# A change to a kernel

A Trainium2 kernel in Tile. Each change is traced through the code before it is run; then its result is given, and at the end why.

## The kernel

This version passes the check below.

~~~python
from contextlib import ExitStack
import concourse.bass as bass
import concourse.tile as tile
from concourse.ap import dram_disjoint_views
from concourse import mybir
from concourse.masks import make_identity
from concourse._compat import with_exitstack
F32 = mybir.dt.float32
U32 = mybir.dt.uint32
BF16 = mybir.dt.bfloat16
AF = mybir.ActivationFunctionType
ALU = mybir.AluOpType
AX = mybir.AxisListType
PSUM = bass.MemoryType.PSUM
DRAM = bass.MemoryType.DRAM
P = 128
TOPK = 4
PER = P - 2
BIG = float(2**23)
@with_exitstack
def kernel_body(
    ctx: ExitStack,
    tc: tile.TileContext,
    x: bass.AP,
    adjT: bass.AP,
    l0_w1: bass.AP,
    l0_b1: bass.AP,
    l0_w2: bass.AP,
    l0_b2: bass.AP,
    l1_w: bass.AP,
    l1_a: bass.AP,
    l2_ws: bass.AP,
    l2_wn: bass.AP,
    l3_k: bass.AP,
    l3_b: bass.AP,
    out: bass.AP,
):
    nc = tc.nc
    N, D = x.shape
    assert D == P
    T = -(-N // P)
    TAIL = N - (T - 1) * P
    KBS = [(k0, min(512, N - k0)) for k0 in range(0, N, 512)]
    NKB = len(KBS)
    GROUPS = [(t, min(t + 4, T)) for t in range(0, T, 4)]
    L0_RES = 5
    TAIL_RES = 6
    def width(t):
        return TAIL if t == T - 1 else P
    def cols(t):
        return slice(t * P, t * P + width(t))
    consts = ctx.enter_context(tc.tile_pool(name="consts", bufs=1))
    keep = ctx.enter_context(tc.tile_pool(name="keep", bufs=1))
    small = ctx.enter_context(tc.tile_pool(name="small", bufs=2))
    lay = ctx.enter_context(tc.tile_pool(name="lay", bufs=1))
    big = ctx.enter_context(tc.tile_pool(name="big", bufs=4))
    dram = ctx.enter_context(tc.tile_pool(name="dram", bufs=1, space=DRAM))
    ps_s = ctx.enter_context(tc.tile_pool(name="ps_s", bufs=2, space=PSUM))
    ps_a = ctx.enter_context(tc.tile_pool(name="ps_a", bufs=1, space=PSUM))
    ident = consts.tile([P, P], F32, name="ident")
    make_identity(nc, ident)
    ones = consts.tile([P, P], F32, name="ones")
    nc.vector.memset(ones, 1.0)
    ln_eps = consts.tile([P, 1], F32, name="ln_eps")
    nc.vector.memset(ln_eps, 1e-5)
    d2_eps = consts.tile([P, 1], F32, name="d2_eps")
    nc.vector.memset(d2_eps, 1e-10)
    xs = keep.tile([P, T, D], F32, name="xs")
    nc.vector.memset(xs[:, T - 1, :], 0.0)
    nc.scalar.dma_start(xs[:, : T - 1, :], x[: (T - 1) * P, :].rearrange("(t p) f -> p t f", p=P))
    nc.scalar.dma_start(xs[:TAIL, T - 1, :], x[(T - 1) * P :, :])
    def load_w(name, w):
        t = consts.tile([P, P], F32, name=name)
        nc.scalar.dma_start(t, w)
        return t
    def load_b(name, b):
        t = consts.tile([P, P], F32, name=name)
        nc.scalar.dma_start(t, bass.AP(tensor=b.tensor, offset=b.offset, ap=[[0, P], [1, P]]))
        return t
    w1, w2 = load_w("w1", l0_w1), load_w("w2", l0_w2)
    wg = load_w("wg", l1_w)
    ws, wn = load_w("ws", l2_ws), load_w("wn", l2_wn)
    w3 = load_w("w3", l3_k)
    b1, b2, b3 = load_b("b1", l0_b1), load_b("b2", l0_b2), load_b("b3", l3_b)
    a_nat = consts.tile([P, 2], F32, name="a_nat")
    with nc.allow_non_contiguous_dma(reason="256 elements"):
        nc.scalar.dma_start(
            a_nat, bass.AP(tensor=l1_a.tensor, offset=l1_a.offset, ap=[[1, P], [P, 2]])
        )
    ident_b = consts.tile([P, P], BF16, name="ident_b")
    nc.vector.tensor_copy(ident_b, ident)
    ones_b = consts.tile([P, P], BF16, name="ones_b")
    nc.vector.memset(ones_b, 1.0)
    node_id = consts.tile([P, T], F32, name="node_id")
    nc.gpsimd.iota(node_id, [[P, T]], base=0, channel_multiplier=1, allow_small_or_imprecise_dtypes=True)
    starts = consts.tile([P, T - 1], F32, name="starts")
    nc.gpsimd.iota(starts, [[PER, T - 1]], base=PER, channel_multiplier=0, allow_small_or_imprecise_dtypes=True)
    zero = consts.tile([P, 2 * T], F32, name="zero")
    nc.vector.memset(zero, 0.0)
    tri = consts.tile([P, P], F32, name="tri")
    nc.gpsimd.affine_select(
        out=tri, in_=ones, pattern=[[-1, P]], compare_op=ALU.is_ge, fill=0.0, base=0, channel_multiplier=1
    )
    pick = ident[:, 0:2]
    one_b = ones_b[:, 0:1]
    order_d = dram.tile([P * T, 2], F32, name="order_d")
    nowhere = consts.tile([P, T, 2], F32, name="nowhere")
    nc.vector.memset(nowhere[:, :, 0:1], 1e6)
    nc.vector.memset(nowhere[:, :, 1:2], -1e5)
    nc.scalar.dma_start(order_d.rearrange("(p t) c -> p t c", t=T), nowhere)
    table = dram.tile([P * T, N + 1], F32, name="table")
    turn = [0]
    def evacuate(dst, src):
        turn[0] ^= 1
        if turn[0]:
            nc.vector.tensor_copy(dst, src)
        else:
            nc.scalar.copy(dst, src)
    def pin(ins):
        return tc.keep_in_program_order(ins)
    def acc(b):
        return ps_a.tile([P, 512], F32, name=f"acc{b}")
    def span(g):
        return slice(GROUPS[g][0] * P, min(GROUPS[g][1] * P, N))
    def layernorm_relu(dst, g):
        t0, t1 = GROUPS[g]
        n = t1 - t0
        st = small.tile([P, 4, 6], F32, name="ln_st")
        mv = small.tile([P, 4, 2], F32, name="ln_mv")
        rs = small.tile([P, 4], F32, name="ln_rs")
        for t in range(t0, t1):
            nc.vector.bn_stats(st[:, t - t0, :], xs[:, t, :])
            nc.vector.bn_aggr(mv[:, t - t0, :], st[:, t - t0, :])
        root = nc.scalar.activation(rs[:, :n], mv[:, :n, 1], AF.Sqrt, bias=ln_eps)
        nc.vector.reciprocal(rs[:, :n], rs[:, :n])
        for t in range(t0, t1):
            nc.vector.tensor_scalar(
                dst[:, t, :],
                xs[:, t, :],
                mv[:, t - t0, 0:1],
                rs[:, t - t0 : t - t0 + 1],
                op0=ALU.subtract,
                op1=ALU.mult,
            )
        nc.scalar.activation(dst[:, t0:t1, :], dst[:, t0:t1, :], AF.Relu)
        return root
    def scale_nodes(dst, src, v, t0, t1):
        nc.vector.tensor_tensor(
            dst[:, t0:t1, :],
            src[:, t0:t1, :],
            v[:, t0:t1, None].to_broadcast([P, t1 - t0, D]),
            ALU.mult,
        )
    def inv_sqrt(name, v):
        r = small.tile([P, T], F32, name=name + "_s")
        nc.scalar.activation(r, v, AF.Sqrt)
        d = keep.tile([P, T], F32, name=name)
        nc.vector.reciprocal(d, r)
        return d
    def transposed(dst, src, g):
        t0, t1 = GROUPS[g]
        p = ps_s.tile([P, 512], F32, name="ps")
        for t in range(t0, t1):
            o = (t - t0) * P
            nc.tensor.transpose(
                p[:, o : o + width(t)], src[: width(t), t, :], ident[: width(t), : width(t)]
            )
        evacuate(dst[:, span(g)], p[:, : span(g).stop - span(g).start])
    def node_product(srcT, w, g, use):
        t0, t1 = GROUPS[g]
        p = ps_s.tile([P, 4, P], F32, name="ps")
        for t in range(t0, t1):
            if w is None:
                nc.tensor.transpose(p[: width(t), t - t0, :], srcT[:, cols(t)], ident)
            else:
                nc.tensor.matmul(
                    p[: width(t), t - t0, :], srcT[:, cols(t)], w, start=True, stop=True
                )
        for t in range(t0, t1):
            use(t, p[: width(t), t - t0, :])
    resident = {}
    pools = {}
    def chunk(i):
        if i in resident:
            return resident[i]
        if i >= T - pools["n"]:
            c = resident[i] = pools["res"].tile([P, N], F32, name=f"res{i}")
        else:
            c = big.tile([P, N + 1], F32, name="chunk", tag="big")
        pin(nc.sync.dma_start(c[: width(i), :N], adjT[i * P : i * P + width(i), :]))
        return c
    def aggregate(y, done, more=None, closed=True):
        out = [acc(b) for b in range(NKB)]
        last = T - pools["n"]
        def product(i, b):
            k0, n = KBS[b]
            w = width(i)
            nc.tensor.matmul(
                out[b][:, :n],
                y[:w, i, :],
                chunk(i)[:w, k0 : k0 + n],
                start=(i == 0),
                stop=(i == T - 1 and closed),
            )
        for i in range(last):
            if more is not None:
                more(i)
            resident[i] = chunk(i)
            for b in range(NKB):
                product(i, b)
            del resident[i]
            if i % 2 and last + i // 2 < T:
                chunk(last + i // 2)
        if more is not None:
            for i in range(last, T):
                more(i)
        for b in range(NKB):
            for i in range(last, T):
                product(i, b)
            if b:
                done(b - 1, out)
        done(NKB - 1, out)
    NG = len(GROUPS)
    degs = keep.tile([P, T], F32, name="degs")
    nc.vector.memset(degs, 1.0)
    l0 = ExitStack()
    res = l0.enter_context(tc.tile_pool(name="l0_res", bufs=1))
    pools.update(res=res, n=L0_RES)
    part = lay.tile([P, N], F32, name="part", tag="U")
    for i in range(T):
        c = chunk(i)
        w = width(i)
        if i == 0:
            nc.vector.tensor_copy(part, c[:, :N])
        else:
            nc.vector.tensor_tensor(part[:w, :], part[:w, :], c[:w, :N], ALU.add)
    pd = ps_s.tile([P, 512], F32, name="ps")
    for t in range(T):
        nc.tensor.matmul(
            pd[: width(t), t : t + 1], part[:, cols(t)], ones[:, :1], start=True, stop=True
        )
    nc.vector.tensor_copy(degs[:, : T - 1], pd[:, : T - 1])
    nc.vector.tensor_copy(degs[:TAIL, T - 1 :], pd[:TAIL, T - 1 : T])
    dinv = inv_sqrt("dinv", degs)
    h0 = lay.tile([P, T, D], F32, name="h0", tag="H")
    for g in range(NG):
        layernorm_relu(h0, g)
    nc.gpsimd.tensor_tensor(xs, xs, b2[:, None, :].to_broadcast([P, T, D]), ALU.add)
    y1 = lay.tile([P, T, D], F32, name="y1", tag="Y")
    for t0, t1 in GROUPS:
        scale_nodes(y1, h0, dinv, t0, t1)
    uT = lay.tile([P, N], F32, name="u1T", tag="U")
    z = lay.tile([P, T, D], F32, name="z", tag="Z")
    zT = lay.tile([P, N], F32, name="zT", tag="T")
    sq = keep.tile([P, T, 1], F32, name="sq")
    parts = res.tile([P, T, 3], BF16, name="parts")
    rest = res.tile([P, T, 2], F32, name="rest")
    sq_rows = res.tile([3, N], BF16, name="sq_rows")
    nc.vector.memset(z[:, T - 1, :], 0.0)
    def make_z(t, p):
        w = width(t)
        nc.vector.scalar_tensor_tensor(
            z[:w, t, :], p, dinv[:w, t : t + 1], b1[:w, :], op0=ALU.mult, op1=ALU.add
        )
    def to_z(g, s1):
        t0, t1 = GROUPS[g]
        k0, n = KBS[g]
        evacuate(uT[:, k0 : k0 + n], s1[g][:, :n])
        node_product(uT, w1, g, make_z)
        zv = z[:, t0:t1, :]
        nc.vector.scalar_tensor_tensor(zv, zv, 0.1, zv, op0=ALU.mult, op1=ALU.max)
        for t in range(t0, t1):
            junk = small.tile([P, D], F32, name="junk")
            nc.scalar.activation(junk, z[:, t, :], AF.Square, accum_out=sq[:, t, :])
        transposed(zT, z, g)
        r0, r1, r2 = sq[:, t0:t1, :], rest[:, t0:t1, 0:1], rest[:, t0:t1, 1:2]
        b0, b1_, b2_ = (parts[:, t0:t1, c : c + 1] for c in range(3))
        nc.vector.tensor_scalar(b0, r0, -0.5, None, op0=ALU.mult)
        nc.vector.scalar_tensor_tensor(r1, r0, -0.5, b0, op0=ALU.mult, op1=ALU.subtract)
        nc.vector.tensor_copy(b1_, r1)
        nc.vector.tensor_tensor(r2, r1, b1_, ALU.subtract)
        nc.vector.tensor_copy(b2_, r2)
        p = ps_s.tile([P, 512], F32, name="ps")
        for t in range(t0, t1):
            o = (t - t0) * P
            w = width(t)
            nc.tensor.matmul(
                p[:3, o : o + w], parts[:w, t, :], ident_b[:w, :w], start=True, stop=True
            )
        evacuate(sq_rows[:, span(g)], p[:3, : span(g).stop - span(g).start])
    aggregate(y1, to_z)
    wgT = consts.tile([P, P], F32, name="wgT")
    wga = consts.tile([P, 2], F32, name="wga")
    rep = consts.tile([P, P], F32, name="rep")
    p = ps_s.tile([P, 512], F32, name="ps")
    pin(nc.tensor.transpose(p[:, :P], wg, ident))
    nc.vector.tensor_copy(wgT, p[:, :P])
    p = ps_s.tile([P, 512], F32, name="ps")
    nc.tensor.matmul(p[:, :2], wgT, a_nat, start=True, stop=True)
    nc.vector.tensor_copy(wga, p[:, :2])
    nc.vector.tensor_scalar(rep, ones, wga[:, 1:2], None, op0=ALU.mult)
    top_v = keep.tile([P, T, 8], F32, name="top_v")
    top_i = keep.tile([P, T, 8], U32, name="top_i")
    strips = []
    nc.vector.memset(top_v[:, T - 1, :], 0.0)
    for t in range(T):
        w = width(t)
        s = big.tile([P, N + 1], F32, name="strip", tag="big")[:, :N]
        zz = [acc(b) for b in range(NKB)]
        for b, (k0, n) in enumerate(KBS):
            mm = nc.tensor.matmul(
                zz[b][:w, :n], zT[:, cols(t)], zT[:, k0 : k0 + n], start=True, stop=False
            )
            if t == 1 and b == 0:
                pin(mm)
        for b, (k0, n) in enumerate(KBS):
            nc.tensor.matmul(
                zz[b][:w, :n], ones_b[:3, :w], sq_rows[:, k0 : k0 + n], start=False, stop=True
            )
            nc.scalar.copy(s[:w, k0 : k0 + n], zz[b][:w, :n])
        strips.append(s)
        nc.vector.max(top_v[:w, t, :], s[:w, :])
        if t < T - 2:
            nc.vector.max_index(top_i[:w, t, :], top_v[:w, t, :], s[:w, :])
    def find_last(t):
        w = width(t)
        pin(nc.vector.max_index(top_i[:w, t, :], top_v[:w, t, :], strips[t][:w, :]))
    sim = keep.tile([P, T, TOPK], F32, name="sim")
    pin(
        nc.vector.scalar_tensor_tensor(
            sim, top_v[:, :, :TOPK], -2.0, sq.to_broadcast([P, T, TOPK]), op0=ALU.mult, op1=ALU.add
        )
    )
    pin(nc.vector.tensor_scalar(sim, sim, 0.0, None, op0=ALU.max))
    nc.scalar.activation(sim, sim, AF.Sqrt, bias=d2_eps)
    nc.scalar.activation(sim, sim, AF.Exp, scale=-0.5)
    find_last(T - 2)
    deg2 = small.tile([P, T, 1], F32, name="deg2")
    pin(nc.vector.tensor_reduce(deg2, sim, AX.X, ALU.add))
    deg2s = small.tile([P, T], F32, name="deg2s")
    pin(nc.vector.tensor_tensor(deg2s, deg2[:, :, 0], degs, ALU.add))
    dinv2 = inv_sqrt("dinv2", deg2s)
    y2 = lay.tile([P, T, D], F32, name="y2", tag="Y")
    ydr = dram.tile([N, D], F32, name="ydr")
    for t0, t1 in ((0, T // 2), (T // 2, T)):
        for t in range(t0, t1):
            if t % 2:
                nc.scalar.mul(y2[:, t, :], h0[:, t, :], dinv2[:, t : t + 1])
            else:
                nc.vector.tensor_scalar(
                    y2[:, t, :], h0[:, t, :], dinv2[:, t : t + 1], None, op0=ALU.mult
                )
        e = min(t1, T - 1)
        nc.scalar.dma_start(
            ydr[t0 * P : e * P, :].rearrange("(t p) f -> p t f", p=P), y2[:, t0:e, :]
        )
    nc.scalar.dma_start(ydr[(T - 1) * P :, :], y2[:TAIL, T - 1, :])
    find_last(T - 1)
    near = lay.tile([P, T, D], F32, name="near", tag="Z")
    def add_near(t, late=False):
        w = width(t)
        for k in range(TOPK):
            g = res.tile([P, D], F32, name="gath", bufs=24)
            nc.gpsimd.indirect_dma_start(
                out=g[:w, :],
                out_offset=None,
                in_=ydr[:, :],
                in_offset=bass.IndirectOffsetOnAxis(ap=top_i[:w, t, k : k + 1], axis=0),
            )
            if k == 0:
                first_term = nc.vector.tensor_scalar(
                    near[:w, t, :], g[:w, :], sim[:w, t, :1], None, op0=ALU.mult
                )
                if late:
                    pin(first_term)
            else:
                nc.vector.scalar_tensor_tensor(
                    near[:w, t, :],
                    g[:w, :],
                    sim[:w, t, k : k + 1],
                    near[:w, t, :],
                    op0=ALU.mult,
                    op1=ALU.add,
                )
    def vec(name, n=T, dt=F32):
        return keep.tile([P, n], dt, name=name)
    u2T = lay.tile([P, N], F32, name="u2T", tag="U")
    h1 = lay.tile([P, T, D], F32, name="h1", tag="H")
    hT = lay.tile([P, N], F32, name="h1T", tag="T")
    row_all = lay.tile([P, N], F32, name="row_all", tag="Y")
    r_nat, c_nat = vec("r_nat"), vec("c_nat")
    nc.vector.memset(r_nat[:, T - 1 :], 0.0)
    nc.vector.memset(c_nat[:, T - 1 :], 0.0)
    r_max = vec("r_max", NG)
    def add_l0(t, p):
        w = width(t)
        nc.vector.scalar_tensor_tensor(
            xs[:w, t, :], p, dinv2[:w, t : t + 1], xs[:w, t, :], op0=ALU.mult, op1=ALU.add
        )
    def to_h1(g, s2):
        t0, t1 = GROUPS[g]
        k0, n = KBS[g]
        for t in range(t0, t1):
            w = width(t)
            o = (t - t0) * P
            mm = nc.tensor.matmul(
                s2[g][:, o : o + w],
                near[:w, t, :],
                ident[:w, :w],
                start=False,
                stop=(t == t1 - 1),
            )
            if t == t0:
                tc.keep_in_program_order(mm)
        evacuate(u2T[:, k0 : k0 + n], s2[g][:, :n])
        node_product(u2T, w2, g, add_l0)
        return layernorm_relu(h1, g)
    def terms(g):
        t0, t1 = GROUPS[g]
        k0, n = KBS[g]
        transposed(hT, h1, g)
        p = ps_s.tile([P, 512], F32, name="ps")
        nc.tensor.matmul(p[:, :n], rep, hT[:, k0 : k0 + n], start=True, stop=True)
        nc.scalar.copy(row_all[:, k0 : k0 + n], p[:, :n])
        p = ps_s.tile([P, 512], F32, name="ps")
        for t in range(t0, t1):
            w = width(t)
            o = t - t0
            nc.tensor.matmul(p[:w, o : o + 1], hT[:, cols(t)], wga[:, 0:1], start=True, stop=True)
        dg = small.tile([P, 512], F32, name="dg")
        for a, e, w in ((t0, min(t1, T - 1), P), (max(t0, T - 1), t1, TAIL)):
            if a >= e:
                continue
            nc.vector.tensor_copy(c_nat[:w, a:e], p[:w, a - t0 : e - t0])
            m = slice(a * P, a * P + (e - a) * w)
            dv = dg[:w, : (e - a) * w].rearrange("p (t k) -> p t k", k=w)
            nc.vector.tensor_tensor(
                dv,
                row_all[:w, m].rearrange("p (t k) -> p t k", k=w),
                ident[:w, None, :w].to_broadcast([w, e - a, w]),
                ALU.mult,
            )
            nc.vector.tensor_reduce(r_nat[:w, a:e], dv, AX.X, ALU.add)
        nc.vector.tensor_reduce(r_max[:, g : g + 1], row_all[:, k0 : k0 + n], AX.X, ALU.max)
    roots = []
    def done_l0(g, s2):
        if g >= NG - 2:
            terms(g - 1)
        roots.append(to_h1(g, s2))
        if 0 < g < NG - 2:
            terms(g - 1)
        for late in {1: (3,), 3: (4,), 4: (5,)}.get(g, ()):
            for t in range(*GROUPS[late]):
                add_near(t, late=True)
    for t in range(GROUPS[2][1]):
        add_near(t)
    aggregate(y2, done_l0, closed=False)
    terms(NG - 1)
    root = roots[-1]
    with tc.issue_after(root.ins):
        tables = nc.scalar.preload_act_table_set("natural_log_exp_and_others")
    l0.close()
    pools.clear()
    resident.clear()
    l1 = ExitStack()
    row = l1.enter_context(tc.tile_pool(name="l1_row", bufs=4))
    flags = l1.enter_context(tc.tile_pool(name="l1_flags", bufs=3))
    spare = l1.enter_context(tc.tile_pool(name="l1_spare", bufs=1))
    def rowtile(name):
        return row.tile([P, N + 1], F32, name=name, tag="row")
    rmax, cmax = vec("rmax", 1), vec("cmax", 1)
    nc.vector.tensor_reduce(rmax, r_max, AX.X, ALU.max)
    c_hi = vec("c_hi", 1)
    nc.vector.tensor_reduce(c_hi, c_nat[:, : T - 1], AX.X, ALU.max)
    nc.vector.tensor_tensor(c_hi[:TAIL], c_hi[:TAIL], c_nat[:TAIL, T - 1 :], ALU.max)
    p = ps_s.tile([P, 512], F32, name="ps")
    nc.tensor.matmul(p[:, :P], c_hi.to_broadcast([P, P]), ident, start=True, stop=True)
    nc.vector.tensor_reduce(cmax, p[:, :P], AX.X, ALU.max)
    cmx = vec("cmx", 1)
    nc.vector.tensor_scalar(cmx, cmax, rmax, -1.0, op0=ALU.add, op1=ALU.mult)
    r_n, c_n = vec("r_n"), vec("c_n")
    nc.vector.tensor_scalar(r_n, r_nat, rmax, None, op0=ALU.subtract)
    nc.vector.tensor_scalar(c_n, c_nat, rmax, None, op0=ALU.add)
    w_n, s_n, sig = vec("w_n"), vec("s_n"), vec("sig")
    c99, hb = vec("c99"), vec("hb")
    nc.vector.tensor_scalar(c99, c_n, 0.99, None, op0=ALU.mult)
    nc.vector.tensor_scalar(hb, c_n, 0.0, -0.495, op0=ALU.max, op1=ALU.mult)
    with tc.issue_after(tables.ins):
        nc.scalar.activation(w_n, r_n, AF.Exp, scale=0.01)
        nc.scalar.activation(s_n, c_n, AF.Exp, scale=0.99)
        last_exp = nc.scalar.activation(sig, hb, AF.Exp)
    sg = lay.tile([P, N], BF16, name="sg", tag="H")
    signs = vec("signs")
    nc.vector.memset(signs[:, T - 1 :], 0.0)
    cnt = [acc(b) for b in range(NKB)]
    tot = [ps_s.tile([P, 512], F32, name="ps") for _ in range(2)]
    for t in range(T):
        w = width(t)
        rt = r_nat[:w, t : t + 1]
        a, e = t * P, t * P + w
        mk = flags.tile([P, N], BF16, name="mask")
        if a:
            nc.vector.tensor_scalar(mk[:w, :a], row_all[:w, :a], rt, None, op0=ALU.is_lt)
        if e < N:
            nc.vector.tensor_scalar(mk[:w, e:], row_all[:w, e:], rt, None, op0=ALU.is_le)
        eq = small.tile([P, P], F32, name="eq")
        nc.vector.scalar_tensor_tensor(
            eq[:w, :w], row_all[:w, a:e], rt, tri[:w, :w], op0=ALU.is_equal, op1=ALU.mult
        )
        nc.vector.scalar_tensor_tensor(
            mk[:w, a:e], row_all[:w, a:e], rt, eq[:w, :w], op0=ALU.is_le, op1=ALU.subtract
        )
        for b, (k0, n) in enumerate(KBS):
            nc.tensor.matmul(
                cnt[b][:1, :n],
                one_b[:w, :],
                mk[:w, k0 : k0 + n],
                start=(t == 0),
                stop=(t == T - 1),
            )
        with tc.issue_after(last_exp.ins):
            nc.scalar.activation(
                sg[:w, :],
                row_all[:w, :],
                AF.Sign,
                bias=c_nat[:w, t : t + 1],
                accum_out=signs[:w, t : t + 1],
            )
        if t % 2:
            c = rowtile("chunk")
        else:
            c = big.tile([P, N + 1], F32, name="chunk", tag="big")
        pin(nc.sync.dma_start(c[:w, :N], adjT[t * P : t * P + w, :]))
        for b, (k0, n) in enumerate(KBS):
            g = 32 * (b % 4)
            nc.tensor.matmul(
                tot[b // 4][g : g + 32, :n],
                w_n[:w, t : t + 1].to_broadcast([w, 32]),
                c[:w, k0 : k0 + n],
                start=(t == 0),
                stop=(t == T - 1),
            )
    cnt_row = lay.tile([P, N], F32, name="cnt_row", tag="U")
    for b, (k0, n) in enumerate(KBS):
        evacuate(cnt_row[:1, k0 : k0 + n], cnt[b][:1, :n])
    cn = acc(0)
    for t in range(T):
        nc.tensor.transpose(cn[: width(t), t : t + 1], cnt_row[:1, cols(t)], ident[:1, :1])
    def places(q, n):
        ge = spare.tile([P, T, n, T - 1], F32, name="ge", tag="spare")
        nc.vector.tensor_tensor(
            ge,
            q[:, :, :, None].to_broadcast([P, T, n, T - 1]),
            starts[:, None, None, :].to_broadcast([P, T, n, T - 1]),
            ALU.is_ge,
        )
        qt = small.tile([P, T, n], F32, name="qt")
        nc.vector.tensor_reduce(qt, ge, AX.X, ALU.add)
        return qt
    rank = keep.tile([P, T, 1], F32, name="rank")
    nc.vector.memset(rank[:, T - 1 :, :], 0.0)
    nc.vector.tensor_copy(rank[:, : T - 1, 0], cn[:, : T - 1])
    nc.vector.tensor_copy(rank[:TAIL, T - 1 :, 0], cn[:TAIL, T - 1 : T])
    qt = places(rank, 1)
    at = keep.tile([P, T, 1], F32, name="at")
    nc.vector.scalar_tensor_tensor(at, rank, 22.0, zero[:, :T, None], op0=ALU.mult, op1=ALU.add)
    nc.vector.scalar_tensor_tensor(at, qt, 1.0 - 22.0 * PER, at, op0=ALU.mult, op1=ALU.add)
    to_u = vec("to_u", dt=U32)
    to_ins = nc.vector.tensor_scalar(to_u, at[:, :, 0], 2.0 * T, None, op0=ALU.add)
    pay = keep.tile([P, T, 2], F32, name="pay")
    nc.vector.tensor_copy(pay[:, :, 0], node_id)
    nc.vector.tensor_copy(pay[:, :, 1], r_n)
    apart = dram_disjoint_views(order_d[:, :], T)
    for t in range(T):
        w = width(t)
        nc.gpsimd.indirect_dma_start(
            out=apart[t],
            out_offset=bass.IndirectOffsetOnAxis(ap=to_u[:w, t : t + 1], axis=0),
            in_=pay[:w, t, :],
            in_offset=None,
        )
    srt = keep.tile([P, T, 2], F32, name="srt")
    nc.scalar.dma_start(srt, order_d.rearrange("(p t) c -> p t c", t=T))
    moving = []
    def row_place():
        m = big.tile([P, N + 1], F32, name="mov", tag="big")
        moving.append(m)
        return m
    def fetch(t):
        m = moving[t] if t < len(moving) else row_place()
        if t:
            pin(nc.vector.memset(m[:, N : N + 1], 0.0))
        nc.gpsimd.indirect_dma_start(
            out=m[:, :N],
            out_offset=None,
            in_=adjT[:, :],
            in_offset=bass.IndirectOffsetOnAxis(ap=src_u[:, t : t + 1], axis=0),
            bounds_check=N - 1,
            oob_is_err=False,
        )
    first = row_place()
    tots = spare.tile([P, 1024], F32, name="tots", tag="spare")
    for g, p0, p1 in ((0, 0, 128), (1, 0, 32 * (NKB - 5)), (1, 32 * (NKB - 5), 32 * (NKB - 4))):
        n = KBS[4 * g + p0 // 32][1]
        x0 = tots[p0:p1, 512 * g : 512 * g + n]
        nc.scalar.copy(x0, tot[g][p0:p1, :n])
        nc.vector.scalar_tensor_tensor(x0, x0, 0.0, x0, op0=ALU.is_equal, op1=ALU.add)
    nc.vector.memset(first[0:1, :N], 0.0)
    nc.vector.memset(first[:, N : N + 1], 0.0)
    nc.vector.memset(first[0:1, N : N + 1], 1.0)
    for b, (k0, n) in enumerate(KBS):
        g = 32 * (b % 4)
        (nc.scalar, nc.sync)[b % 2].dma_start(
            first[1:2, k0 : k0 + n],
            tots[g : g + 1, 512 * (b // 4) : 512 * (b // 4) + n],
        )
    src_u = vec("src_u", dt=U32)
    nc.vector.tensor_copy(src_u, srt[:, :, 0])
    for t in range(3):
        fetch(t)
    wk = vec("wk")
    nc.vector.scalar_tensor_tensor(wk, degs, 0.0, w_n, op0=ALU.not_equal, op1=ALU.mult)
    rs = srt[:, :, 1]
    pw, nw, kn = vec("pw"), vec("nw"), vec("kn")
    nc.scalar.activation(pw, rs, AF.Exp)
    nc.scalar.activation(nw, rs, AF.Exp, scale=0.01)
    nc.vector.tensor_scalar(kn, rs, cmx, None, op0=ALU.max)
    nc.scalar.activation(kn, kn, AF.Exp, scale=-0.99)
    nc.vector.tensor_scalar(pw, pw, pick[:, 0:1], None, op0=ALU.add)
    nc.vector.tensor_scalar(nw, nw, -1.0, pick[:, 1:2], op0=ALU.mult, op1=ALU.add)
    wt = lay.tile([P, T, P], F32, name="wt", tag="U")
    for t0, t1 in GROUPS:
        p = acc(1 + t0 // 4 % 5)
        for t in range(t0, t1):
            o = (t - t0) * P
            nc.tensor.matmul(
                p[:, o : o + P],
                kn[:, t : t + 1].to_broadcast([P, P]),
                ident,
                start=True,
                stop=True,
            )
        for t in range(t0, t1):
            o = (t - t0) * P
            nc.scalar.activation(
                wt[:, t, :],
                p[:, o : o + P],
                AF.Relu,
                scale=pw[:, t : t + 1],
                bias=nw[:, t : t + 1],
            )
    nc.vector.tensor_copy(wt[:, :, 0], pw)
    nc.vector.tensor_copy(wt[:, :, 1], nw)
    xw = lay.tile([P, T, D], F32, name="xw", tag="Z")
    def keep_xw(t, p):
        nc.vector.tensor_copy(xw[: width(t), t, :], p)
    for g in range(NG):
        node_product(hT, wg, g, keep_xw)
    EKBS = KBS[:-1] + [(KBS[-1][0], KBS[-1][1] + 1)]
    nc.sync.dma_start(table[:2, :], moving[0][:2, :])
    for t in range(T):
        if t + 3 < T:
            fetch(t + 3)
        o = rowtile("knots")
        for b, (k0, n) in enumerate(EKBS):
            p = acc(b)
            nc.tensor.matmul(
                p[:, :n], wt[:, t, :], moving[t][:, k0 : k0 + n], start=True, stop=True
            )
            one, two = (nc.vector.tensor_copy, nc.scalar.copy)[:: 1 if (t + b) % 2 else -1]
            if t < T - 1:
                one(moving[t + 1][:2, k0 : k0 + n], p[:2, :n])
            two(o[:, k0 : k0 + n], p[:, :n])
        s0 = 0 if t else 2
        nc.sync.dma_start(table[t * P + s0 : (t + 1) * P, :], o[s0:, :])
    q = keep.tile([P, T, 2], F32, name="q")
    with tc.issue_after(to_ins.ins):
        nc.vector.tensor_scalar(q[:, :, 0], signs, 0.5, N / 2 - 0.25, op0=ALU.mult, op1=ALU.add)
        nc.vector.tensor_scalar(q[:, :, 0], q[:, :, 0], BIG, None, op0=ALU.add)
        nc.vector.tensor_scalar(q[:, :, 0], q[:, :, 0], -BIG, None, op0=ALU.add)
        nc.vector.tensor_scalar(q[:, :, 1], q[:, :, 0], -1.0, None, op0=ALU.add)
        qt = places(q, 2)
        nc.vector.scalar_tensor_tensor(q, qt, 2.0, q, op0=ALU.mult, op1=ALU.add)
        hi_u, lo_u = vec("hi_u", dt=U32), vec("lo_u", dt=U32)
        nc.vector.tensor_scalar(hi_u, q[:, :, 0], 2.0, None, op0=ALU.add)
        nc.vector.tensor_scalar(lo_u, q[:, :, 1], 2.0, None, op0=ALU.add)
        nc.vector.tensor_scalar(row_all, row_all, rmax, 0.99, op0=ALU.subtract, op1=ALU.mult)
    l1.close()
    l1 = ExitStack()
    fin = l1.enter_context(tc.tile_pool(name="l1_fin", bufs=1))
    py = [acc(b) for b in range(NKB)]
    for ta in range(0, T, 2):
        pair = list(range(ta, min(ta + 2, T)))
        n2 = len(pair)
        rows = []
        v = small.tile([P, 2, 5], F32, name="lam")
        if width(pair[-1]) < P:
            nc.vector.memset(v, 1.0)
        for x_, t in enumerate(pair):
            w = width(t)
            lo = big.tile([P, N + 1], F32, name="lo", tag="big")
            hi = fin.tile([P, N + 1], F32, name="hi", bufs=4)
            for dst, idx in ((lo, lo_u), (hi, hi_u)):
                nc.gpsimd.indirect_dma_start(
                    out=dst[:w, :],
                    out_offset=None,
                    in_=table[:, :],
                    in_offset=bass.IndirectOffsetOnAxis(ap=idx[:w, t : t + 1], axis=0),
                )
            e_lo, e_hi = lo[:w, N : N + 1], hi[:w, N : N + 1]
            nc.vector.tensor_tensor(v[:w, x_, 0:1], e_hi, e_lo, ALU.subtract)
            nc.vector.tensor_tensor(v[:w, x_, 1:2], s_n[:w, t : t + 1], e_lo, ALU.subtract)
            rows.append((lo, hi))
        d, up, lam, kap, sc = (v[:, :n2, c : c + 1] for c in range(5))
        nc.vector.tensor_scalar(d, d, 1e-37, None, op0=ALU.max)
        nc.vector.reciprocal(d, d)
        nc.vector.tensor_tensor(lam, up, d, ALU.mult)
        nc.vector.tensor_scalar(lam, lam, 1e-25, 1.0, op0=ALU.max, op1=ALU.min)
        nc.vector.reciprocal(kap, lam)
        nc.vector.tensor_scalar(kap, kap, -1.0, None, op0=ALU.add)
        nc.vector.tensor_tensor(sc, lam, sig[:, ta : ta + n2, None], ALU.mult)
        for x_, t in enumerate(pair):
            w = width(t)
            lo, hi = rows[x_]
            num = hi[:w, :N]
            if t % 3 == 2:
                top = lay.tile([P, N], F32, name="topT", tag="T")[:w, :]
            else:
                top = fin.tile([P, N], F32, name="top", bufs=2)[:w, :]
            nc.vector.scalar_tensor_tensor(
                num, lo[:w, :N], v[:w, x_, 3:4], num, op0=ALU.mult, op1=ALU.add
            )
            nc.scalar.activation(num, num, AF.Ln, scale=v[:w, x_, 4:5])
            if t % 4 == 0:
                nc.vector.tensor_scalar(
                    top, row_all[:w, :], c99[:w, t : t + 1], 0.0, op0=ALU.add, op1=ALU.max
                )
            else:
                nc.scalar.activation(top, row_all[:w, :], AF.Relu, bias=c99[:w, t : t + 1])
            nc.vector.tensor_tensor(top, top, num, ALU.subtract)
            nc.scalar.activation(top, top, AF.Exp, bias=hb[:w, t : t + 1])
            for b, (k0, n) in enumerate(KBS):
                nc.tensor.matmul(
                    py[b][:, :n],
                    xw[:w, t, :],
                    top[:, k0 : k0 + n],
                    start=(t == 0),
                    stop=(t == T - 1),
                )
    l1.close()
    tl = ctx.enter_context(ExitStack())
    pools.update(res=tl.enter_context(tc.tile_pool(name="t_res", bufs=1)), n=TAIL_RES)
    yT = lay.tile([P, N], F32, name="yT", tag="U")
    attended = lay.tile([P, T, D], F32, name="attended", tag="Y")
    for b, (k0, n) in enumerate(KBS):
        evacuate(yT[:, k0 : k0 + n], py[b][:, :n])
    def attend(t, p):
        w = width(t)
        nc.vector.tensor_scalar(attended[:w, t, :], p, wk[:w, t : t + 1], None, op0=ALU.mult)
    def ahead(step, lead):
        def more(i):
            if i == 0:
                for g in range(min(lead + 1, NG)):
                    step(g)
            elif i % 4 == 0 and i // 4 + lead < NG:
                step(i // 4 + lead)
        return more
    rdeg = keep.tile([P, T], F32, name="rdeg")
    nc.vector.tensor_scalar(rdeg, degs, 1.0, None, op0=ALU.max)
    nc.vector.reciprocal(rdeg, rdeg)
    u3T = lay.tile([P, N], F32, name="u3T", tag="U")
    h2 = lay.tile([P, T, D], F32, name="h2", tag="H")
    h2T = lay.tile([P, N], F32, name="h2T", tag="T")
    def add_x(t, p):
        w = width(t)
        nc.vector.tensor_tensor(xs[:w, t, :], p, xs[:w, t, :], ALU.add)
    def to_h2(g, s3):
        k0, n = KBS[g]
        evacuate(u3T[:, k0 : k0 + n], s3[g][:, :n])
        node_product(u3T, None, g, add_x)
        layernorm_relu(h2, g)
    aggregate(attended, to_h2, ahead(lambda g: node_product(yT, None, g, attend), 1))
    def own(i):
        if i % 2 == 0 and 4 <= i < 4 + 2 * NG:
            g = (i - 4) // 2
            transposed(h2T, h2, g)
            node_product(h2T, ws, g, add_x)
    u4T = lay.tile([P, N], F32, name="u4T", tag="U")
    h3 = lay.tile([P, T, D], F32, name="h3", tag="Y")
    def add_l2(t, p):
        w = width(t)
        nc.vector.scalar_tensor_tensor(
            xs[:w, t, :], p, rdeg[:w, t : t + 1], xs[:w, t, :], op0=ALU.mult, op1=ALU.add
        )
    def to_h3(g, s4):
        k0, n = KBS[g]
        evacuate(u4T[:, k0 : k0 + n], s4[g][:, :n])
        node_product(u4T, wn, g, add_l2)
        layernorm_relu(h3, g)
    aggregate(h2, to_h3, own)
    u5T = lay.tile([P, N], F32, name="u5T", tag="Z")
    def add_l3(t, p):
        w = width(t)
        r = small.tile([P, D], F32, name="l3")
        nc.vector.tensor_tensor(r[:w, :], p, b3[:w, :], ALU.add)
        nc.vector.scalar_tensor_tensor(
            xs[:w, t, :], r[:w, :], 0.0, xs[:w, t, :], op0=ALU.max, op1=ALU.add
        )
        if t == T - 1:
            nc.sync.dma_start(out[t * P :, :], xs[:w, t, :])
        if t % 4 == 3 or t == T - 2:
            t0 = t - t % 4
            nc.sync.dma_start(
                out[t0 * P : (t + 1) * P, :].rearrange("(t p) f -> p t f", p=P),
                xs[:, t0 : t + 1, :],
            )
    def to_out(g, s5):
        k0, n = KBS[g]
        evacuate(u5T[:, k0 : k0 + n], s5[g][:, :n])
        node_product(u5T, w3, g, add_l3)
    aggregate(h3, to_out)
_INS = [
    "x",
    "adj",
    "L0_gnn_W1",
    "L0_gnn_b1",
    "L0_gnn_W2",
    "L0_gnn_b2",
    "L1_gnn_W",
    "L1_gnn_a",
    "L2_gnn_W_self",
    "L2_gnn_W_neigh",
    "L3_gnn_kernel",
    "L3_gnn_bias",
]
def kernel(**inputs):
    import numpy as _np
    import concourse.bacc as _bacc
    import concourse.tile as _tile
    from concourse import mybir as _mybir
    from concourse.bass_utils import run_bass_kernel_spmd as _run
    nc = _bacc.Bacc("TRN2", target_bir_lowering=False, num_devices=1)
    arrays, args = {}, []
    for name in _INS:
        a = _np.asarray(inputs[name])
        a = _np.ascontiguousarray(a.T if name == "adj" else a)
        arrays[f"in_{name}_dram"] = a
        args.append(
            nc.dram_tensor(
                f"in_{name}_dram", a.shape, _mybir.dt.from_np(a.dtype), kind="ExternalInput"
            ).ap()
        )
    o = nc.dram_tensor(
        "out_0_dram", tuple(inputs["x"].shape), _mybir.dt.float32, kind="ExternalOutput"
    ).ap()
    with _tile.TileContext(nc) as tc:
        kernel_body(tc, *args, o)
    r = _run(nc, [arrays], core_ids=[0])
    return r.results[0]["out_0_dram"]
~~~

## The check

Each version is built for the chip and then run in the instruction-level simulator with its race detector on. The run must end, and the outputs must be finite and agree with the reference within bounds. A version can fail by a data race, a semaphore race, a deadlock, NaN or inf, wrong values, a read of memory that it has not written, or a refusal by the build. The simulator fills memory that was never written with NaN and refuses most reads of bytes that still belong to an earlier tile. Tile gives a tile its slot at its first write; tiles of one tag take their slots in the order in which the code first writes them, while other ready work may be reordered; a deadlock over slots is found when the kernel is built.

## Change 1, to the kernel above

~~~diff
--- before.py
+++ after.py
@@ -226,18 +226,34 @@
     l0 = ExitStack()
     res = l0.enter_context(tc.tile_pool(name="l0_res", bufs=1))
     pools.update(res=res, n=L0_RES)
-    part = lay.tile([P, N], F32, name="part", tag="U")
+    sums = [ps_s.tile([P, 512], F32, name="ps") for _ in range(2)]
     for i in range(T):
         c = chunk(i)
         w = width(i)
-        if i == 0:
-            nc.vector.tensor_copy(part, c[:, :N])
-        else:
-            nc.vector.tensor_tensor(part[:w, :], part[:w, :], c[:w, :N], ALU.add)
-    pd = ps_s.tile([P, 512], F32, name="ps")
+        for b, (k0, n) in enumerate(KBS):
+            g = 32 * (b % 4)
+            nc.tensor.matmul(
+                sums[b // 4][g : g + 32, :n],
+                ones[:w, :32],
+                c[:w, k0 : k0 + n],
+                start=(i == 0),
+                stop=(i == T - 1),
+            )
+    sum_rows = res.tile([P, 1024], F32, name="sum_rows")
+    for half, p0, p1 in ((0, 0, 128), (1, 0, 32 * (NKB - 5)), (1, 32 * (NKB - 5), 32 * (NKB - 4))):
+        n = KBS[4 * half + p0 // 32][1]
+        evacuate(sum_rows[p0:p1, 512 * half : 512 * half + n], sums[half][p0:p1, :n])
+    pd = acc(0)
     for t in range(T):
+        b = t // 4
+        g = 32 * (b % 4)
+        o = 512 * (b // 4) + P * (t % 4)
         nc.tensor.matmul(
-            pd[: width(t), t : t + 1], part[:, cols(t)], ones[:, :1], start=True, stop=True
+            pd[: width(t), t : t + 1],
+            sum_rows[g : g + 1, o : o + width(t)],
+            ones[g : g + 1, :1],
+            start=True,
+            stop=True,
         )
     nc.vector.tensor_copy(degs[:, : T - 1], pd[:, : T - 1])
     nc.vector.tensor_copy(degs[:TAIL, T - 1 :], pd[:TAIL, T - 1 : T])
~~~

### Trace

1. The diff, hunk by hunk.
 - `part` (lay, tag U) goes. `sums` takes two `ps` tiles from `ps_s`, which has 2 slots of one bank each.
 - The vector adds become matmuls of `ones[:w, :32]` with `c[:w, k0:k0+n]` into `sums[b // 4][g : g + 32, :n]`.
 - `sum_rows` [P, 1024] F32 is new in `l0_res` and is filled by three `evacuate` calls.
 - `pd` moves from a `ps` tile to `acc(0)`. Its matmuls now read `sum_rows[g : g + 1, ...]` and `ones[g : g + 1, :1]`, with K=1 and g in 0, 32, 64, 96.
 - The two copies into `degs` are unchanged.

2. Sizes. N is not printed. The constants `22.0` in `at` and `T` in `order_d` give T=22. `32 * (NKB - 5)` must name one quadrant, and PSUM holds 2 + NKB banks, so NKB=6. The last block is 2560 to N and TAIL = N - 2688. N=2708 (TAIL=20, last n=148) is used as the working value; nothing below depends on the exact tail.

3. First matmuls. i=0, b=0: output `sums[0][0:32, :512]`, K=128, M=32, start=True. b=3: output partitions 96:128. b=4: `sums[1][0:32]`. b=5: `sums[1][32:64, :148]`. Does the start of b=1 destroy b=0's partial sum? The Trainium skill's PSUM page says that `first_mm` clears one bank over the quadrants written, and each b has its own quadrant of its bank. At i=10 all six only accumulate. At i=21, K=20 reads `c[:20]`, which the DMA wrote, and stop=True. All row positions start at 0, and the column position equals the output's start partition. The groups hold.

4. Slots. Both `ps` slots are held through the loop and until the evacuations. Does anything ask for a third `ps` in that time? `pd = acc(0)` does not, and the next `ps` is in `to_z`, after the readers of `sums`. `acc0` has one slot, released by the copies to `degs` before `aggregate` writes `out[0]`. Chunks use big's 4 slots for i<17 and resident tiles for 17..21, with the matmul as reader instead of the vector add. No cycle appears.

5. Evacuation. half=0: partitions 0:128, n=512. half=1: 0:32 with n=KBS[4][1]=512, then 32:64 with index 4+1=5 and n=148. The engines alternate vector, scalar, vector. The last two touch one bank from two engines, in different quadrants, and Tile serializes two engines on one bank. Three calls flip the parity of later `evacuate` calls, each of which is still legal on either engine.

6. Are all bytes that `pd` reads written? t=0: row 0, columns 0:128. t=15: b=3, g=96, o=384, columns 384:512. t=16: b=4, g=0, o=512. t=21: b=5, g=32, o=512+128=640, columns 640:660, and 512:660 was written on partitions 32:64. Every read is covered, and each row in a quadrant holds the same column sum. The degree values come out as before up to rounding.

7. Space, since `l0_res` grows by 4096 bytes. In bytes per partition with 32-byte padding:
 - consts 8384, keep 16160, small 2×4384=8768, lay 4×11264+10848=55904, big 4×10848=43392; sum 132608.
 - `l0_res`: 5×10848=54240, parts 160, rest 192, sq_rows 5440, gath 24×512=12288, sum_rows 4096; sum 76416.
 - Total 209024 against about 208 KiB. It fits by about 3,800. Tag U stays because `u1T` and `wt` use it, so the loss of `part` frees nothing.

8. Operand rules for `pd`. lhsT and rhs both start at partition g, one of 0/32/64/96, all of which the TensorE page accepts as row positions. The output starts at partition 0 with M=128. Both operands are F32. No refusal follows.

9. Which part of the array does each `pd` matmul use? K=1 at partition g puts it in the row group of g:
 - t=0..3: row tile 0
 - t=4..7: row tile 32
 - t=8..11: row tile 64
 - t=12..15: row tile 96
 - t=16..19: row tile 0
 - t=20, 21: row tile 32

 All 22 write `pd[: width(t), t : t + 1]`, a single 2 KiB bank, over all four quadrants (t=21 only quadrant 0).

10. Does anything separate t=3 (row tile 0) from t=4 (row tile 32)? Both are TensorE instructions, back to back, writing disjoint columns 3 and 4 of acc0's bank. Disjoint columns carry no data dependency, and Tile gives two TensorE instructions on one bank queue order only. The Trainium skill's PSUM page states that different row tiles cannot access the same bank at the same time and that software must synchronize them; it reports collisions, and silently wrong sums at 1 to 2 columns per matmul. Its TensorE page says that matmuls in distinct row groups run concurrently, with starts about 4 ns apart.

11. Could queue order close this? Matmuls complete in program order, but that does not stop t=4 from overlapping t=3 in time. No semaphore, other engine or separate PSUM tile stands between them. The same pattern returns at t=7/8, 11/12, 15/16 and 19/20. The old code read `part[:, cols(t)]` with K=128 from partition 0, so it had no such pair. The later `tot` and `cn` matmuls always start at row 0, so they do not share the hazard either.

12. Weighing. Sums, slots, coverage, space and operand starts all close. What stays open is the set of unordered writes from different row tiles into the bank of `pd`, a PSUM bank conflict present on every schedule that keeps these matmuls adjacent. The values would be finite and right if the simulator modelled no overlap, so the doubt is whether the race detector models row tiles. The forecast is a reported PSUM conflict in the `pd` loop, first at t=3 against t=4.

Verdict before the run: it fails with a data race (chance of passing: 24 in 100).

### Result

The version failed with a data race.

~~~text
PsumBankConflict: PSUM bank conflict (core 0): PE WRITE(acc0_318) and the earlier PE WRITE(acc0_318) both use PSUM bank 2, partitions 0-31, and nothing orders them: the earlier instruction is PE instruction #136 and engine PE is only synchronized with PE instructions through #130. PSUM collision: two Tensor Engine matmuls from different row tiles (stationary operands at SBUF partitions 0 and 32, tiling mode 32x128) write the same PSUM bank quadrant (partitions 0-127 and 0-127) without ordering. The PE array runs different row tiles of one tiling mode concurrently; on trn2 this is NRT error 1004 (PSUM_COLLISION) at 4 or more fp32 columns per matmul and silently wrong sums at 1-2 columns.
Prior Instruction I-322 :  PE Matmult out=[dt.float32@acc0_318_set+3:[[512, 128], [1, 1]]] in=[dt.float32@ones_83_set:[[128, 1], [1, 1]], dt.float32@sum_rows_314_set+384:[[1024, 1], [1, 128]]] start_tensor_calc=True stop_tensor_calc=True tile_size=(32, 128) tile_position=(0, 0) 
Current Instruction I-323 :  PE Matmult out=[dt.float32@acc0_318_set+4:[[512, 128], [1, 1]]] in=[dt.float32@ones_83_set+4096:[[128, 1], [1, 1]], dt.float32@sum_rows_314_set+32768:[[1024, 1], [1, 128]]] start_tensor_calc=True stop_tensor_calc=True tile_size=(32, 128) tile_position=(32, 0) 
~~~

## Trying a fix

Step 10 found this: `acc0_318_set+3` and `+4` are t=3 and t=4, stationary operands at partitions 0 and 32, unordered in bank 2. Each row tile needs its own PSUM tile; one `acc(b)` per block of four t also covers the later boundaries in step 11.

~~~diff
--- before.py
+++ after.py
@@ -244,5 +244,5 @@
         n = KBS[4 * half + p0 // 32][1]
         evacuate(sum_rows[p0:p1, 512 * half : 512 * half + n], sums[half][p0:p1, :n])
-    pd = acc(0)
+    pd = [acc(b) for b in range(NKB)]
     for t in range(T):
         b = t // 4
@@ -250,5 +250,5 @@
         o = 512 * (b // 4) + P * (t % 4)
         nc.tensor.matmul(
-            pd[: width(t), t : t + 1],
+            pd[b][: width(t), t : t + 1],
             sum_rows[g : g + 1, o : o + width(t)],
             ones[g : g + 1, :1],
@@ -256,6 +256,8 @@
             stop=True,
         )
-    nc.vector.tensor_copy(degs[:, : T - 1], pd[:, : T - 1])
-    nc.vector.tensor_copy(degs[:TAIL, T - 1 :], pd[:TAIL, T - 1 : T])
+    for b, (t0, t1) in enumerate(GROUPS):
+        e = min(t1, T - 1)
+        nc.vector.tensor_copy(degs[:, t0:e], pd[b][:, t0:e])
+    nc.vector.tensor_copy(degs[:TAIL, T - 1 :], pd[NKB - 1][:TAIL, T - 1 : T])
     dinv = inv_sqrt("dinv", degs)
     h0 = lay.tile([P, T, D], F32, name="h0", tag="H")
~~~

Each bank now receives matmuls from one row tile only: blocks 0 and 4 share row tile 0 but not a bank. The six `acc` banks are idle before `aggregate`, whose writes wait for the copies, so PSUM stays at eight banks and SBUF is unchanged. With T=22 the last full copy covers column 20 and the tail copy column 21. The main remaining risk is a fault further on that the first conflict hid, such as rounding of the degrees. Chance of passing: 88 in 100.

The patched version passed the check.

The run confirms the patched version in the simulator; it was not run on a chip. The patch cures the fault: `pd[b]` receives writes from one row tile only, and blocks 0 and 4, and likewise 1 and 5, share a row tile but no bank. It adds no order between the matmuls. It gives up the single bank and the single full copy, since six copies and the tail copy now fill `degs`. No other printed place needs the mend.

## Why change 1 failed

The rule is on the Trainium skill's PSUM page: different row tiles may not access one bank at the same time, and software must order them. Before the change, `part[:, cols(t)]` with K=128 from partition 0 kept the degree matmuls in one row position. A chip would be harmed: the page measured silently wrong sums at 1-2 columns, and each write here is one column.

The trace in hindsight. Steps 9 to 11 decided it and hold. Step 8's "with M=128" is false for t=21, where `width(t)` is TAIL; it changes nothing. Step 2's N=2708 was a working value, since N is not printed, and its "nothing below depends on the exact tail" is false: the space count of step 7 depends on N. With N=2708 it recounts to 209024 and leaves about 3,800, but with N=2816, which also gives T=22 and NKB=6, the same sum is 213504, over about 212,800. That the patched version passed shows that it fits at the real N. The result settles the doubt in step 12: the race detector does model row tiles. The patched version keeps the `sums` matmuls, the evacuations and `sum_rows`, so those pass in the simulator too.

To carry over. When small-K matmuls are changed to read operands at different start partitions (0, 32, 64, 96), check that those of different row tiles do not write one PSUM bank unordered, even in disjoint columns.
